# A change to a kernel

A Trainium2 kernel in Tile for eight cores. Each change is traced through the code before it is run; then its result is given, and at the end why.

## The inputs

From the reference program:

~~~python
kernel_name = 'mk_hybrid_d1_jaxref_r4_600c7b'
~~~

The reference program's inputs, by name, type and shape, before any split over the cores:

~~~text
L0_attn_a_x: bfloat16 [8, 512, 256]
L0_attn_a_wq: bfloat16 [256, 256]
L0_attn_a_wk: bfloat16 [256, 256]
L0_attn_a_wv: bfloat16 [256, 256]
L0_attn_a_wo: bfloat16 [256, 256]
L0_attn_a_w1: bfloat16 [256, 704]
L0_attn_a_w2: bfloat16 [704, 256]
L0_attn_a_w3: bfloat16 [256, 704]
L0_attn_a_ln1_g: bfloat16 [256]
L0_attn_a_ln1_b: bfloat16 [256]
L0_attn_a_ln2_g: bfloat16 [256]
L0_attn_a_ln2_b: bfloat16 [256]
L0_attn_b_w_q: bfloat16 [256, 256]
L0_attn_b_w_k: bfloat16 [256, 256]
L0_attn_b_w_v: bfloat16 [256, 256]
L0_attn_b_w_o: bfloat16 [256, 256]
L0_ffn_gate_w: bfloat16 [8, 256]
L0_ffn_fc1_w: bfloat16 [8, 1024, 256]
L0_ffn_fc1_b: bfloat16 [8, 1, 1024]
L0_ffn_fc2_w: bfloat16 [8, 1024, 256]
L0_ffn_fc2_b: bfloat16 [8, 1, 256]
~~~

## The kernel

This version passes the check below.

~~~python
import contextlib
import numpy as np
import ml_dtypes
import concourse.bass as bass
import concourse.tile as tile
from concourse import mybir
from concourse.libnrt import PhysicalAddress, get_dma_mask_from_physical, logical_to_physical_core_id
from concourse.kernels.custom_comms.mesh import tile_mesh_allgather_device
F32 = mybir.dt.float32
BF = mybir.dt.bfloat16
HF = mybir.dt.float16
U32 = mybir.dt.uint32
I32 = mybir.dt.int32
ACT = mybir.ActivationFunctionType
OP = mybir.AluOpType
AX = mybir.AxisListType
EPS = 1e-5
NEG = -1e30
CORES = [list(range(8))]
def input_shard_spec():
    cores = ("core_a", "core_b", "hbm")
    return {"L0_attn_a_x": (cores, None, None), "L0_ffn_fc1_w": (cores, None, None)}
def _tables():
    hd = 16
    freqs = 1.0 / 10000.0 ** (np.arange(0, hd, 2, dtype=np.float32) / hd)
    ang = np.outer(np.arange(512, dtype=np.float32), freqs)
    c, s = np.cos(ang).T, np.sin(ang).T
    rope = np.zeros((128, 512), np.float32)
    for h in range(4):
        for i in range(8):
            rope[32 * h + 2 * i] = c[i]
            rope[32 * h + 2 * i + 1] = c[i]
            rope[32 * h + 16 + 2 * i] = -s[i]
            rope[32 * h + 16 + 2 * i + 1] = s[i]
    i = np.arange(128)[:, None]
    j = np.arange(128)[None, :]
    ninf = np.float32(NEG)
    prev = np.where(j >= i, 0.0, ninf)
    cur = np.where(j <= i, 0.0, ninf)
    allm = np.full((128, 128), ninf)
    mq0 = np.concatenate([allm, cur, prev, cur], 1)
    mq1 = np.concatenate([prev, cur, prev, cur], 1)
    mk = np.concatenate([cur.T, prev.T, cur.T, prev.T], 1)
    masks = np.concatenate([mq0, mq1, mk], 1).astype(ml_dtypes.bfloat16)
    dm = np.zeros((128, 128), np.float32)
    for h in range(4):
        for r in range(16):
            dm[32 * h + r, 32 * h + r] = 1
            dm[32 * h + 16 + r, 32 * h + r] = 1
    ident = np.eye(128, dtype=np.float32)
    triu = np.triu(np.ones((128, 128), np.float32), 1)
    sel = np.zeros((128, 128), np.float32)
    for h in range(4):
        sel[32 * h:32 * h + 16, 32 * h + 16] = 1
    bfc = np.concatenate([ident, dm, triu, np.ones((128, 128)), sel], 1).astype(ml_dtypes.bfloat16)
    onesrow = np.zeros((128, 1), np.float32)
    onesrow[16::32] = 64.0
    rowscale = np.ones((128, 1), np.float32)
    rowscale[16::32] = -1.0 / 128
    rowlift = np.zeros((128, 1), np.float32)
    rowlift[16::32] = 60 * 4 / 64.0
    before = (np.arange(8)[None, :] < np.arange(8)[:, None]).astype(np.float32)
    return rope, masks, bfc, np.concatenate([ident, onesrow, rowscale, rowlift], 1), before
def kernel(tc, ins, outs):
    nc = tc.nc
    PE, V, A, G = nc.tensor, nc.vector, nc.scalar, nc.gpsimd
    rope_np, masks_np, bfc_np, fc_np, before_np = _tables()
    rope_d = nc.inline_tensor(rope_np, name="t_rope")
    masks_d = nc.inline_tensor(masks_np, name="t_masks")
    bfc_d = nc.inline_tensor(bfc_np, name="t_bfc")
    fc_d = nc.inline_tensor(fc_np, name="t_fc")
    before_d = nc.inline_tensor(before_np, name="t_before")
    pid = nc.sync.partition_id()
    with (
        tc.sbuf_pool(name="const", bufs=1) as cp,
        tc.sbuf_pool(name="work", bufs=1) as wp,
        tc.psum_pool(name="psS", bufs=3) as ps_s,
        tc.psum_pool(name="psO", bufs=1) as ps_o,
    ):
        def ct(shape, dt, name):
            return cp.tile(shape, dt, name=name)
        def pss():
            return ps_s.tile([128, 2, 512], F32, name="pss")
        turn = [0]
        def pso(which=None):
            if which is None:
                turn[0] ^= 1
                which = turn[0]
            return ps_o.tile([128, 512], F32, name=f"pso{which}")
        x_sb = ct([128, 4, 256], BF, "x_sb")
        nc.sync.dma_start(out=x_sb[:], in_=ins["L0_attn_a_x"][0].rearrange("(t p) d -> p t d", p=128))
        bfc = ct([128, 5, 128], BF, "bfc")
        nc.scalar.dma_start(out=bfc[:], in_=bfc_d[:, :].rearrange("p (a b) -> p a b", a=5))
        ident, dmat, triu, ones, sel = [bfc[:, i, :] for i in range(5)]
        fc = ct([128, 131], F32, "fc")
        nc.scalar.dma_start(out=fc[:], in_=fc_d[:, :])
        onesrow, rowscale, rowlift = [fc[:, i:i + 1] for i in (128, 129, 130)]
        stage = ct([128, 128], BF, "stage")
        V.memset(stage[:], 0.0)
        rows = {}
        at = 0
        nc.scalar.dma_start(out=stage[0:64, :], in_=ins["L0_ffn_fc1_b"][:, 0, :].rearrange("e (t p) -> (e t) p", p=128))
        nc.scalar.dma_start(out=stage[64:80, :], in_=ins["L0_ffn_gate_w"][:, :].rearrange("e (t p) -> (e t) p", p=128))
        for n, nm in enumerate(("ln1_g", "ln1_b", "ln2_g", "ln2_b")):
            nc.scalar.dma_start(out=stage[80 + 2 * n:82 + 2 * n, :],
                                in_=ins["L0_attn_a_" + nm][:].rearrange("(t p) -> t p", p=128))
        def load_kd(name, src, cols):
            t = ct([128, 2, cols], BF, name)
            nc.sync.dma_start(out=t[:], in_=src[:, :].rearrange("(k p) c -> p k c", p=128))
            return t
        wq = load_kd("wq", ins["L0_attn_a_wq"], 256)
        wk = load_kd("wk", ins["L0_attn_a_wk"], 256)
        wv = load_kd("wv", ins["L0_attn_a_wv"], 256)
        early = wp.tile([128, 2, 8, 512], BF, name="every")
        early = early[:].rearrange("p a b c -> p (a b c)").rearrange("p (a b) -> p a b", a=8)
        fc1n = early[:, 2:4, :].rearrange("p a (t d) -> p (a t) d", t=4)
        fc1t = early[:, 4:6, :].rearrange("p a b -> p (a b)")
        bqn = early[:, 0, :].rearrange("p (g c) -> p g c", g=4)
        bkn = early[:, 1, :].rearrange("p (g c) -> p g c", g=4)
        nc.scalar.dma_start(out=fc1n, in_=ins["L0_ffn_fc1_w"][0].rearrange("(t p) d -> p t d", p=128))
        rope = ct([128, 512], F32, "rope")
        nc.sync.dma_start(out=rope[:], in_=rope_d[:, :])
        masks = ct([128, 3, 512], BF, "masks")
        nc.sync.dma_start(out=masks[:], in_=masks_d[:, :].rearrange("p (a b) -> p a b", a=3))
        wo = load_kd("wo", ins["L0_attn_a_wo"], 256)
        w1 = load_kd("w1", ins["L0_attn_a_w1"], 704)
        w3 = load_kd("w3", ins["L0_attn_a_w3"], 704)
        w2 = ct([128, 6, 256], BF, "w2")
        nc.sync.dma_start(out=w2[:, 0:5, :], in_=ins["L0_attn_a_w2"][0:640, :].rearrange("(t p) c -> p t c", p=128))
        nc.sync.dma_start(out=w2[0:64, 5, :], in_=ins["L0_attn_a_w2"][640:704, :])
        fc2 = [ct([128, 8, 256], BF, f"fc2_{e}") for e in range(8)]
        for e in range(8):
            nc.sync.dma_start(out=fc2[e][:], in_=ins["L0_ffn_fc2_w"][e].rearrange("(t p) d -> p t d", p=128))
        b2 = ct([8, 256], BF, "b2")
        nc.sync.dma_start(out=b2[:], in_=ins["L0_ffn_fc2_b"][:, 0, :])
        V.memset(bqn, 0.0)
        V.memset(bkn, 0.0)
        for h in range(4):
            for t_, nm in ((bqn, "w_q"), (bkn, "w_k")):
                src = ins["L0_attn_b_" + nm][:, :].rearrange("(g h r) c -> h r g c", h=4, r=16)
                nc.sync.dma_start(out=t_[32 * h:32 * h + 16, :, :], in_=src[h])
        bvn = load_kd("bvn", ins["L0_attn_b_w_v"], 256)
        bon = load_kd("bon", ins["L0_attn_b_w_o"], 256)
        before = ct([128, 8], F32, "before")
        nc.sync.dma_start(out=before[:], in_=before_d[bass.ds(pid, 1), :].to_broadcast([128, 8]))
        ident_h = ct([128, 128], HF, "ident_h")
        V.tensor_copy(ident_h[:], ident)
        ident_h = ident_h[:]
        ident_m = ct([128, 128], BF, "ident_m")
        V.tensor_scalar(ident_m[:], ident, 1.0 / 64.0, None, OP.mult)
        ident_m = ident_m[:]
        neghalf = ct([128, 4], F32, "neghalf")
        V.memset(neghalf[:], -0.5)
        def transposes(dst, blocks, evac):
            n = len(blocks)
            done = 0
            while done < n:
                m = min(16, n - done)
                p = pss()
                pb = p[:].rearrange("p a b -> p (a b)").bitcast(BF)
                for i in range(m):
                    PE.transpose(pb[:, i * 128:(i + 1) * 128], blocks[done + i], ident)
                evac(dst[:, done * 128:(done + m) * 128], pb[:, 0:m * 128])
                done += m
        def acopy(o, i):
            A.copy(o, i)
        def vcopy(o, i):
            V.tensor_copy(o, i)
        def ln_stats(src, nm):
            st = wp.tile([128, 4, 6], F32, name="st_" + nm)
            mv = wp.tile([128, 4, 2], F32, name="mv_" + nm)
            for t in range(4):
                V.bn_stats(st[:, t, :], src[:, t, :])
                V.bn_aggr(mv[:, t, :], st[:, t, :])
            return mv
        def rsqrt_eps(v, nm):
            ve = wp.tile([128, 4], F32, name="ve_" + nm)
            V.tensor_scalar(ve[:], v, EPS, None, OP.add)
            r = wp.tile([128, 4], F32, name="r_" + nm)
            G.tensor_tensor(r[:], ve[:], neghalf[:], OP.pow)
            return r
        def normed(dst, src, mv, r):
            for t in range(4):
                V.tensor_scalar(dst[:, t, :], src[:, t, :], mv[:, t, 0:1], r[:, t:t + 1], OP.subtract, OP.mult)
        def to_T(src, evac2, bank=None):
            for k in range(2):
                pb = bank()[:, 0, :].bitcast(HF) if bank else pso()[:].bitcast(HF)
                for t in range(4):
                    PE.transpose(pb[:, t * 128:(t + 1) * 128], src[:, t, k * 128:(k + 1) * 128], ident_h)
                evac2(k, pb[:, 0:512])
        zer = ct([128, 512], BF, "zer")
        G.memset(zer[:], 0.0)
        negms = [ct([128, 4, 4, 32], BF, f"negm{i}") for i in range(2)]
        for t_ in negms:
            G.memset(t_[:], 0.0)
        def attention(nm, q, k, vaug, window, fills, osb=None):
            if osb is None:
                osb = wp.tile([128, 4, 256], HF, name="osb_")
            qa = wp.tile([128, 4, 512], HF, name="qa_")
            chunks = [(g, [hp]) for g in range(4) for hp in range(2)]
            if window:
                chunks = [(0, [0]), (0, [1]), (1, [0, 1]), (2, [0, 1]), (3, [0]), (3, [1])]
            fills = list(fills)
            pos = {}
            pending = []
            def max_unit(c, g, hp, u):
                negm = negms[c % 2]
                p = pss()
                if window:
                    for hh in range(2):
                        PE.matmul(p[:, hh, :], ident, masks[:, u, :], start=True, stop=True)
                    for tt in range(2):
                        t = 2 * u + tt
                        for hh in range(2):
                            r0 = 32 * (2 * hp + hh)
                            lo = max(0, t - 1)
                            w = (t + 1 - lo) * 128
                            PE.matmul(p[:, hh, tt * 256 + 256 - w:tt * 256 + 256],
                                      q[r0:r0 + 32, g, t * 128:(t + 1) * 128],
                                      k[r0:r0 + 32, g, lo * 128:(t + 1) * 128],
                                      start=False, stop=True, skip_group_check=True)
                    V.tensor_reduce(negm[:, 2 * u:2 * u + 2, 2 * hp:2 * hp + 2, 16].rearrange("p t h -> p h t"),
                                    p[:].rearrange("p h (t c) -> p h t c", t=2), AX.X, OP.max, negate=True)
                else:
                    for hh in range(2):
                        r0 = 32 * (2 * hp + hh)
                        PE.matmul(p[:, hh, :], q[r0:r0 + 32, g, u * 128:(u + 1) * 128], k[r0:r0 + 32, g, :],
                                  start=True, stop=True)
                    V.tensor_reduce(negm[:, u, 2 * hp:2 * hp + 2, 16], p[:], AX.X, OP.max, negate=True)
            def max_close(c, g, hps):
                negm = negms[c % 2]
                h0, nh = 2 * hps[0], 2 * len(hps)
                r0, r1 = 32 * h0, 32 * (h0 + nh)
                pn = pso(0)
                if not window:
                    PE.matmul(pn[r0:r1, :], ident_h[:, r0:r1], q[:, g, :], start=True, stop=True)
                for t in range(4):
                    PE.matmul(pn[r0:r1, t * 128:(t + 1) * 128],
                              negm[:, t, h0:h0 + nh, :].rearrange("p a b -> p (a b)"), ident_m,
                              start=window, stop=True, skip_group_check=True)
                if window:
                    V.tensor_tensor(qa[r0:r1, g, :], q[r0:r1, g, :], pn[r0:r1, :], OP.add)
                else:
                    A.copy(qa[r0:r1, g, :], pn[r0:r1, :])
            def exp_unit(g, hp, u):
                p = pss()
                pr = wp.tile([128, 2, 512], HF, name="prob", bufs=6)
                width = 384 if (window and u == 1) else 512
                if window:
                    for hh in range(2):
                        PE.matmul(p[:, hh, 0:width], ident, masks[:, 2, 0:width], start=True, stop=True)
                    for tt in range(2):
                        s = 2 * u + tt
                        w = min(2, 4 - s) * 128
                        for hh in range(2):
                            r0 = 32 * (2 * hp + hh)
                            PE.matmul(p[:, hh, tt * 256:tt * 256 + w], k[r0:r0 + 32, g, s * 128:(s + 1) * 128],
                                      qa[r0:r0 + 32, g, s * 128:s * 128 + w],
                                      start=False, stop=True, skip_group_check=True)
                else:
                    for hh in range(2):
                        r0 = 32 * (2 * hp + hh)
                        PE.matmul(p[:, hh, :], k[r0:r0 + 32, g, u * 128:(u + 1) * 128], qa[r0:r0 + 32, g, :],
                                  start=True, stop=True)
                A.activation(pr[:, :, 0:width], p[:, :, 0:width], ACT.Exp, scale=0.25)
                pending.append(lambda: pv_unit(g, hp, u, pr))
            def pv_unit(g, hp, u, pr):
                if g not in pos:
                    po = pso(1)
                    pos[g] = po[:, 0:272].rearrange("p (t h c) -> p t h c", t=4, h=4)
                    PE.matmul(po[:, 0:272], ident, zer[:, 0:272], start=True, stop=True)
                pov = pos[g]
                for hh in range(2):
                    h = 2 * hp + hh
                    if window:
                        jobs = [(t, s, (s % 2) * 256 + (t - s) * 128)
                                for s in (2 * u, 2 * u + 1) for t in (s, s + 1) if t < 4]
                    else:
                        jobs = [(t, u, t * 128) for t in range(4)]
                    for t, s, off in jobs:
                        PE.matmul(pov[:, t, h, :], pr[:, hh, off:off + 128], vaug[:, s, 4 * g + h, :],
                                  start=False, stop=True, skip_group_check=True)
                if hp == 1 and u == (1 if window else 3):
                    rec = wp.tile([128, 4, 4, 1], F32, name="rec", bufs=2)
                    V.reciprocal(rec[:], pov[:, :, :, 16:17])
                    V.tensor_tensor(osb[:, :, 64 * g:64 * g + 64].rearrange("p t (h c) -> p t h c", h=4),
                                    pov[:, :, :, 0:16], rec[:].to_broadcast([128, 4, 4, 16]), OP.mult)
            eq = []
            close = None
            for c in range(len(chunks) + 1):
                mq = []
                if c < len(chunks):
                    g, hps = chunks[c]
                    mq = [(c, g, hp, u) for hp in hps for u in range(2 if window else 4)]
                n = 0
                while mq or eq or close:
                    if mq:
                        max_unit(*mq.pop(0))
                        n += 1
                    late = []
                    if close and (n >= 1 or not mq):
                        max_close(*close)
                        cc, cg, chps = close
                        late = [(cg, hp, u) for hp in chps for u in range(2 if window else 4)]
                        close = None
                    if eq:
                        exp_unit(*eq.pop(0))
                    eq += late
                    if fills:
                        fills.pop(0)()
                    while len(pending) > 2:
                        pending.pop(0)()
                    if not mq and c < len(chunks) and not close:
                        break
                if c < len(chunks):
                    close = (c,) + chunks[c]
            for f in fills:
                f()
            while pending:
                pending.pop(0)()
            return osb
        def project_out(osb, wo_, nm):
            oT = wp.tile([128, 2, 512], HF, name="oT_")
            to_T(osb, lambda k, pb: A.copy(oT[:, k, :], pb))
            p = pss()
            pv = p[:].rearrange("p a (b c) -> p (a b) c", b=2)
            for t in range(4):
                for k in range(2):
                    PE.matmul(pv[:, t, :], oT[:, k, t * 128:(t + 1) * 128], wo_[:, k, :], start=(k == 0), stop=(k == 1))
            return pv
        def vproj(xT, w, nm):
            vaug = wp.tile([128, 4, 16, 17], HF, name="vaug_")
            G.memset(vaug[:, :, :, 16:17], 1.0)
            p = pss()
            pv = p[:].rearrange("p a (b c) -> p (a b) c", b=2)
            for t in range(4):
                for k in range(2):
                    PE.matmul(pv[:, t, :], xT[:, k, t * 128:(t + 1) * 128], w[:, k, :], start=(k == 0), stop=(k == 1))
            for t in range(4):
                A.copy(vaug[:, t, :, 0:16], pv[:, t, :].rearrange("p (h c) -> p h c", h=16))
            return vaug
        def pad_w(src, nm):
            t = ct([128, 2, 16, 32], BF, nm)
            for k in range(2):
                s = src[:, k, :].rearrange("p (h c) -> p h c", h=16)
                G.tensor_copy(t[:, k, :, 0:16], s)
                s2 = src[:, k, :].rearrange("p (h i two) -> p h i two", h=16, two=2)
                d2 = t[:, k, :, 16:32].rearrange("p h (i two) -> p h i two", two=2)
                G.tensor_copy(d2[:, :, :, 0], s2[:, :, :, 1])
                G.tensor_copy(d2[:, :, :, 1], s2[:, :, :, 0])
            return t
        mv = ln_stats(x_sb, "a")
        var = mv[:, :, 1]
        ve2 = wp.tile([128, 2, 4], F32, name="ve2")
        V.tensor_scalar(ve2[:, 0, :], var, EPS, None, OP.add)
        V.tensor_scalar(ve2[:, 1, :], var, 1.0 + EPS, EPS * EPS, OP.mult, OP.add)
        neg8 = wp.tile([128, 8], F32, name="neg8")
        V.memset(neg8[:], -0.5)
        r12 = wp.tile([128, 2, 4], F32, name="r12")
        G.tensor_tensor(r12[:].rearrange("p a b -> p (a b)"), ve2[:].rearrange("p a b -> p (a b)"), neg8[:], OP.pow)
        r1, r2 = r12[:, 0, :], r12[:, 1, :]
        wqp = pad_w(wq, "wqp")
        wkp = pad_w(wk, "wkp")
        xa = wp.tile([128, 4, 256], HF, name="xa")
        normed(xa, x_sb, mv, r2)
        pt = pss()
        ptb = pt[:].rearrange("p a b -> p (a b)").bitcast(BF)
        PE.transpose(ptb[:, 0:128], stage[:], ident)
        svec = ct([128, 128], F32, "svec")
        V.tensor_copy(svec[:], ptb[:, 0:128])
        gateT = ct([128, 2, 8], BF, "gateT")
        V.tensor_copy(gateT[:], svec[:, 64:80].rearrange("p (e k) -> p k e", k=2))
        xaT = wp.tile([128, 2, 512], HF, name="xaT")
        def scaled_T(dst, at):
            def evac(k, pb):
                if k:
                    A.activation(dst[:, k, :], pb, ACT.Identity, bias=svec[:, at + 2 + k:at + 3 + k],
                                 scale=svec[:, at + k:at + k + 1])
                else:
                    V.tensor_scalar(dst[:, k, :], pb, svec[:, at + k:at + k + 1], svec[:, at + 2 + k:at + 3 + k],
                                    OP.mult, OP.add)
            return evac
        to_T(xa, scaled_T(xaT, 80))
        qa_ = wp.tile([128, 4, 512], HF, name="q_a")
        ka_ = wp.tile([128, 4, 512], HF, name="k_a")
        rtmp = {}
        def raw(g):
            p = pss()
            for i, w in enumerate((wqp, wkp)):
                for k in range(2):
                    PE.matmul(p[:, i, :], w[:, k, 4 * g:4 * g + 4, :].rearrange("p a b -> p (a b)"), xaT[:, k, :],
                              start=(k == 0), stop=(k == 1))
            rtmp[g] = wp.tile([128, 2, 512], HF, name="rtmp", bufs=2)
            V.tensor_tensor(rtmp[g][:], p[:], rope[:].unsqueeze(1).to_broadcast([128, 2, 512]), OP.mult)
        def rot(g):
            p = pss()
            for i in range(2):
                PE.matmul(p[:, i, :], dmat, rtmp[g][:, i, :], start=True, stop=True)
            A.copy(qa_[:, g, :], p[:, 0, :])
            A.activation(ka_[:, g, :], p[:, 1, :], ACT.Identity, bias=onesrow)
        raw(0)
        raw(1)
        rot(0)
        va = vproj(xaT, wv, "a")
        rot(1)
        osb = attention("a", qa_, ka_, va, True,
                        [lambda: raw(2), lambda: rot(2), lambda: raw(3), lambda: rot(3)])
        ln0 = ct([128, 4, 256], F32, "ln0")
        normed(ln0, x_sb, mv, r1)
        pw = project_out(osb, wo, "a")
        hres = ct([128, 4, 256], F32, "hres")
        for t in range(4):
            V.tensor_tensor(hres[:, t, :], pw[:, t, :], ln0[:, t, :], OP.add)
        transposes(fc1t, [fc1n[:, i // 2, (i % 2) * 128:(i % 2) * 128 + 128] for i in range(16)], acopy)
        fc1a = ct([128, 8, 2048], BF, "fc1a")
        tile_mesh_allgather_device(tc, fc1a[:], fc1t, "R p f -> S p R f", replica_groups=CORES)
        fc1 = [fc1a[:, e, :].rearrange("p (a b) -> p a b", a=16) for e in range(8)]
        bqT = ct([128, 2, 4, 128], BF, "bqT")
        bkT = ct([128, 2, 4, 128], BF, "bkT")
        bvT = ct([128, 2, 2, 128], BF, "bvT")
        boT = ct([128, 2, 2, 128], BF, "boT")
        for t_, n_, ng in ((bqT, bqn, 4), (bkT, bkn, 4), (bvT, bvn, 2), (boT, bon, 2)):
            transposes(t_[:].rearrange("p a b c -> p (a b c)"),
                       [n_[:, g, k * 128:(k + 1) * 128] for k in range(2) for g in range(ng)], acopy)
        mv = ln_stats(hres, "f")
        r = rsqrt_eps(mv[:, :, 1], "f")
        pf = pss()
        pfv = pf[:].rearrange("p a (b c) -> p (a b) c", b=2)
        for i in range(2):
            PE.matmul(pf[:, i, :], ident, zer[:], start=True, stop=True)
        xf = wp.tile([128, 4, 256], HF, name="xa")
        normed(xf, hres, mv, r)
        xfT = wp.tile([128, 2, 512], HF, name="xaT")
        to_T(xf, scaled_T(xfT, 84))
        xres = ct([128, 4, 256], F32, "xres")
        G.tensor_tensor(xres[:], hres[:], x_sb[:], OP.add)
        hg = wp.tile([128, 6, 512], BF, name="H", bufs=2)
        def down_f(ht):
            m = 128 if ht < 5 else 64
            for t in range(4):
                PE.matmul(pfv[:, t, :], hg[0:m, ht, t * 128:(t + 1) * 128], w2[0:m, ht, :],
                          start=False, stop=True, skip_group_check=True)
        for ht in range(6):
            m = 128 if ht < 5 else 64
            p = pss()
            for i, w in enumerate((w1, w3)):
                for k in range(2):
                    PE.matmul(p[0:m, i, :], w[:, k, ht * 128:ht * 128 + m], xfT[:, k, :], start=(k == 0), stop=(k == 1))
            th = wp.tile([128, 512], F32, name="th", bufs=2)
            A.activation(th[0:m, :], p[0:m, 0, :], ACT.Tanh, scale=0.5)
            up = wp.tile([128, 512], BF, name="up", bufs=2)
            A.copy(up[0:m, :], p[0:m, 1, :])
            u = wp.tile([128, 512], BF, name="u", bufs=2)
            V.scalar_tensor_tensor(u[0:m, :], th[0:m, :], 1.0, p[0:m, 0, :], OP.add, OP.mult)
            V.tensor_tensor(hg[0:m, ht, :], u[0:m, :], up[0:m, :], OP.mult)
            if ht:
                down_f(ht - 1)
        down_f(5)
        x1 = ct([128, 4, 256], F32, "ln0")
        for t in range(4):
            V.scalar_tensor_tensor(x1[:, t, :], pfv[:, t, :], 0.5, xres[:, t, :], OP.mult, OP.add)
        lt8 = ct([128, 8, 8], F32, "lt8")
        G.memset(lt8[:], 1.0)
        G.affine_select(out=lt8[:], in_=lt8[:], pattern=[[1, 8], [-1, 8]], compare_op=OP.is_gt, fill=0.0, base=0,
                        channel_multiplier=0)
        iota = ct([128, 1024], HF, "iota")
        G.iota(iota[:], [[1, 1024]], base=0, channel_multiplier=0, allow_small_or_imprecise_dtypes=True)
        iota8 = ct([128, 4, 8], F32, "iota8")
        G.iota(iota8[:], [[0, 4], [1, 8]], base=0, channel_multiplier=0, allow_small_or_imprecise_dtypes=True)
        rhs2 = ct([128, 2, 4, 2], HF, "rhs2")
        G.iota(rhs2[:, :, :, 0], [[0, 2], [128, 4]], base=0, channel_multiplier=1, allow_small_or_imprecise_dtypes=True)
        engs = (mybir.EngineType.PE, mybir.EngineType.Activation, mybir.EngineType.DVE)
        shape = {eng: [eng.shape_register(i) for i in range(8)] for eng in (PE, A, V)}
        def moe(xin, nm, done=None):
            mv = ln_stats(xin, "m" + nm)
            r = rsqrt_eps(mv[:, :, 1], "m" + nm)
            xn = wp.tile([128, 4, 256], F32, name="xn")
            hi = wp.tile([128, 4, 256], HF, name="xa")
            lo = wp.tile([128, 4, 256], HF, name="osb_")
            nmr = wp.tile([128, 4], F32, name="nmr")
            V.scalar_tensor_tensor(nmr[:], mv[:, :, 0], -1.0, r[:], OP.mult, OP.mult)
            normed(xn, xin, mv, r)
            for t in range(4):
                A.activation(hi[:, t, :], xin[:, t, :], ACT.Identity, bias=nmr[:, t:t + 1], scale=r[:, t:t + 1])
            for t in range(4):
                V.tensor_tensor(lo[:, t, :], xn[:, t, :], hi[:, t, :], OP.subtract)
            xT = wp.tile([128, 2, 512], HF, name="xaT")
            to_T(hi, lambda k, pb: A.copy(xT[:, k, :], pb))
            xlo = wp.tile([128, 2, 512], HF, name="oT_")
            to_T(lo, lambda k, pb: V.tensor_copy(xlo[:, k, :], pb), pss)
            pl = pso()
            for t in range(4):
                for i, src in enumerate((xT, xlo)):
                    for k in range(2):
                        PE.matmul(pl[:, t * 8:t * 8 + 8], src[:, k, t * 128:(t + 1) * 128], gateT[:, k, :],
                                  start=(i + k == 0), stop=(i + k == 2))
            lg = wp.tile([128, 4, 8], F32, name="lg")
            V.tensor_copy(lg[:], pl[:, 0:32].rearrange("p (t e) -> p t e", t=4))
            mx = wp.tile([128, 4, 8], F32, name="mx")
            ix = wp.tile([128, 4, 8], U32, name="ix")
            for t in range(4):
                V.max(mx[:, t, :], lg[:, t, :])
            for t in range(4):
                V.max_index(ix[:, t, :], mx[:, t, :], lg[:, t, :])
            ixf = wp.tile([128, 4, 8], F32, name="ixf")
            V.tensor_copy(ixf[:], ix[:])
            mk = wp.tile([128, 2, 4, 8], F32, name="mk")
            mkb = wp.tile([128, 2, 4, 8], BF, name="mkb")
            for j in range(2):
                V.tensor_tensor(mkb[:, j, :, :], iota8[:], ixf[:, :, j:j + 1].to_broadcast([128, 4, 8]), OP.is_equal)
            A.copy(mk[:], mkb[:])
            pcnt = pso()
            for t in range(4):
                PE.matmul(pcnt[:, 0:16], ones, mkb[:, :, t, :], start=(t == 0), stop=(t == 3))
            pc = pso()
            pcv = pc[:, 0:64].rearrange("p (j t e) -> p j t e", j=2, t=4)
            PE.matmul(pc[:, 0:64], triu, mkb[:].rearrange("p j t e -> p (j t e)"), start=True, stop=True)
            for s in range(1, 4):
                PE.matmul(pcv[:, :, s:4, :], ones, mkb[:, :, 0:4 - s, :], start=False, stop=True, skip_group_check=True)
            cnt = wp.tile([128, 2, 8], F32, name="cnt" + nm)
            V.tensor_copy(cnt[:].rearrange("p j e -> p (j e)"), pcnt[:, 0:16])
            allc = wp.tile([128, 8, 16], F32, name="allc" + nm)
            tile_mesh_allgather_device(tc, allc[:], cnt[:].rearrange("p j e -> p (j e)"), "R p f -> S p R f",
                                       replica_groups=CORES)
            loc = wp.tile([128, 2, 4, 8], F32, name="loc")
            A.copy(loc[:], pcv)
            tot = wp.tile([128, 8], F32, name="tot")
            V.tensor_tensor(tot[:], cnt[:, 0, :], cnt[:, 1, :], OP.add)
            ltot = wp.tile([128, 8, 8], F32, name="ltot")
            V.tensor_tensor(ltot[:], lt8[:], tot[:].unsqueeze(1).to_broadcast([128, 8, 8]), OP.mult)
            base = wp.tile([128, 2, 8], F32, name="base")
            V.tensor_reduce(base[:, 0, :], ltot[:], AX.X, OP.add)
            V.tensor_tensor(base[:, 1, :], base[:, 0, :], cnt[:, 0, :], OP.add)
            ci = wp.tile([1, 16], I32, name="ci" + nm)
            V.tensor_scalar(ci[0:1, 0:8], tot[0:1, :], 1.0, None, OP.max)
            V.tensor_copy(ci[0:1, 8:16], base[0:1, 0, :])
            sl = wp.tile([128, 2, 4, 8], F32, name="sl")
            for j in range(2):
                V.tensor_tensor(sl[:, j, :, :], loc[:, j, :, :],
                                base[:, j, :].unsqueeze(1).to_broadcast([128, 4, 8]), OP.add)
            V.tensor_tensor(sl[:], sl[:], mk[:], OP.mult)
            slot = wp.tile([128, 2, 4, 1], F32, name="slot")
            V.tensor_reduce(slot[:, :, :, 0], sl[:], AX.X, OP.add)
            _, vals = nc.values_load_multi_w_load_instructions(
                ci[0:1, 0:16], engines=engs, min_val=0, max_val=1024,
                skip_runtime_bounds_check_because="counts of 512 tokens with two experts each, clamped from below")
            for eng in (PE, A, V):
                for i in range(0, 8, 4):
                    eng.move_shape([shape[eng][e] for e in range(i, i + 4)], [[(1, vals[e])] for e in range(i, i + 4)])
            big = wp.tile([128, 2, 8, 512], BF, name="every")
            bigf = big[:].rearrange("p a b c -> p (a b c)")
            xc = bigf[:, 0:3072].rearrange("p (k s) -> p k s", k=2)
            yc = bigf[:, 3072:6144].rearrange("p (k s) -> p k s", k=2)
            ys = bigf[:, 6144:8192].rearrange("p (s d) -> p s d", s=8)
            G.memset(xc[:, :, 1024:1536], 0.0)
            hot = [wp.tile([128, 2, 1024], HF, name=n) for n in ("q_a", "k_a", "qa_", "xn")]
            px = [pss(), pss()]
            for t in range(4):
                for j in range(2):
                    V.tensor_scalar(hot[t][:, j, :], iota[:], slot[:, j, t, :], None, OP.is_equal)
                srcs = [hot[t][:, 0, :], hot[t][:, 1, :]]
                if t >= 1:
                    both = wp.tile([128, 1024], HF, name="prob", bufs=6)
                    V.tensor_tensor(both[:], srcs[0], srcs[1], OP.add)
                    srcs = [both[:]]
                for k in range(2):
                    for i, sc_ in enumerate(srcs):
                        for h in range(2):
                            PE.matmul(px[k][:, h, :], hi[:, t, k * 128:(k + 1) * 128], sc_[:, h * 512:(h + 1) * 512],
                                      start=(t == 0 and i == 0), stop=(t == 3))
            for k in range(2):
                A.copy(xc[:, k, 0:512], px[k][:, 0, :])
                V.tensor_copy(xc[:, k, 512:1024], px[k][:, 1, :])
            ge = wp.tile([128, 4, 8], F32, name="ge")
            geT = wp.tile([8, 512], BF, name="geT")
            gm = [wp.tile([128, 2, 512], HF, name=n, bufs=2) for n in ("rtmp", "rtmp", "th", "th")]
            sc = wp.tile([128, 8, 2], F32, name="sc")
            def gates():
                gt = wp.tile([128, 2, 4], F32, name="gt")
                dlt = wp.tile([128, 4], F32, name="dlt")
                V.tensor_tensor(dlt[:], mx[:, :, 1], mx[:, :, 0], OP.subtract)
                A.activation(dlt[:], dlt[:], ACT.Exp)
                V.tensor_scalar(gt[:, 0, :], dlt[:], 1.0, None, OP.add)
                V.reciprocal(gt[:, 0, :], gt[:, 0, :])
                V.tensor_tensor(gt[:, 1, :], dlt[:], gt[:, 0, :], OP.mult)
                tmpc = wp.tile([128, 16, 8], F32, name="tmpc")
                V.tensor_tensor(tmpc[:], allc[:].rearrange("p r f -> p f r"),
                                before[:].unsqueeze(1).to_broadcast([128, 16, 8]), OP.mult)
                offs = wp.tile([128, 2, 8], F32, name="offs")
                V.tensor_reduce(offs[:].rearrange("p a b -> p (a b)"), tmpc[:], AX.X, OP.add)
                V.tensor_reduce(tot[:], allc[:, :, 0:8].rearrange("p r f -> p f r"), AX.X, OP.add)
                V.tensor_tensor(offs[:, 1, :], offs[:, 1, :], tot[:], OP.add)
                for j in range(2):
                    V.tensor_tensor(loc[:, j, :, :], loc[:, j, :, :],
                                    offs[:, j, :].unsqueeze(1).to_broadcast([128, 4, 8]), OP.add)
                V.scalar_tensor_tensor(loc[:].rearrange("p a b c -> p (a b c)"), loc[:].rearrange("p a b c -> p (a b c)"),
                                       1024.0, mk[:].rearrange("p a b c -> p (a b c)"), OP.is_lt, OP.mult)
                for j in range(2):
                    V.tensor_tensor(loc[:, j, :, :], loc[:, j, :, :],
                                    gt[:, j, :].unsqueeze(2).to_broadcast([128, 4, 8]), OP.mult)
                gv = wp.tile([128, 2, 4], F32, name="gv")
                V.tensor_reduce(gv[:], loc[:], AX.X, OP.add)
                V.tensor_copy(rhs2[:, :, :, 1], gv[:])
                geb = wp.tile([128, 4, 8], BF, name="geb")
                V.tensor_tensor(geb[:], loc[:, 0, :, :], loc[:, 1, :, :], OP.add)
                pg = pss()
                pgb = pg[:].rearrange("p a b -> p (a b)").bitcast(BF)
                for t in range(4):
                    PE.transpose(pgb[0:8, t * 128:(t + 1) * 128], geb[:, t, :], ident)
                V.tensor_copy(geT[:], pgb[0:8, 0:512])
                pi = pss()
                for s in range(8):
                    for t in range(4):
                        for j in range(2):
                            PE.matmul(pi[:, 0, 2 * s:2 * s + 2], hot[t][:, j, s * 128:(s + 1) * 128], rhs2[:, j, t, :],
                                      start=(t + j == 0), stop=(t == 3 and j == 1))
                V.tensor_copy(sc[:].rearrange("p s c -> p (s c)"), pi[:, 0, 0:16])
            def gate_rows(s):
                G.tensor_scalar(gm[s // 2][:, s % 2, :], iota[:, 0:512], sc[:, s, 0:1], sc[:, s, 1:2], OP.is_equal, OP.mult)
            def fetch(e):
                xe = wp.tile([128, 2, 512], BF, name=("osb_", "oT_")[e % 2])
                V.tensor_copy(xe[:], xc[:, :, bass.ds(vals[8 + e], 512)])
                return xe
            def up(e, xe):
                sp, sa, sv = shape[PE][e], shape[A][e], shape[V][e]
                H = wp.tile([128, 8, 512], BF, name="H", bufs=2)
                for hp in range(4):
                    p = pss()
                    for i in range(2):
                        for k in range(2):
                            PE.matmul(p[:, i, :].shape_from_register(sp), fc1[e][:, 2 * (2 * hp + i) + k, :],
                                      xe[:, k, :].shape_from_register(sp), start=(k == 0), stop=(k == 1))
                    for i in range(2):
                        ht = 2 * hp + i
                        bias = svec[:, e * 8 + ht:e * 8 + ht + 1]
                        if ht in (0, 2, 4, 6, 7):
                            A.activation(H[:, ht, :].shape_from_register(sa), p[:, i, :].shape_from_register(sa),
                                         ACT.Relu, bias=bias)
                        else:
                            V.tensor_scalar(H[:, ht, :].shape_from_register(sv), p[:, i, :].shape_from_register(sv),
                                            bias, 0.0, OP.add, OP.max)
                return H
            def down(e, H):
                sp = shape[PE][e]
                for k in range(2):
                    py = pys[k]
                    for ht in range(8):
                        PE.matmul(py[:].shape_from_register(sp), fc2[e][:, ht, k * 128:(k + 1) * 128],
                                  H[:, ht, :].shape_from_register(sp), start=(ht == 0), stop=(ht == 7))
                    (A.copy if k else V.tensor_copy)(yc[:, k, bass.ds(vals[8 + e], 512)], py[:])
            pys = [pso(0), pso(1)]
            for py in pys:
                PE.matmul(py[:], ident, zer[:], start=True, stop=True)
            xes = {0: xc[:, :, 0:512], 1: fetch(1)}
            hs = {0: up(0, xes[0])}
            for e in range(8):
                if e + 2 < 8:
                    xes[e + 2] = fetch(e + 2)
                if e + 1 < 8:
                    hs[e + 1] = up(e + 1, xes[e + 1])
                if e == 1:
                    gates()
                if 3 <= e < 7:
                    gate_rows(2 * e - 6)
                    gate_rows(2 * e - 5)
                down(e, hs[e])
            for q in range(4):
                ptb = pss()[:].rearrange("p a b -> p (a b)").bitcast(BF)
                for i in range(2):
                    for k in range(2):
                        PE.transpose(ptb[:, i * 256 + k * 128:i * 256 + k * 128 + 128],
                                     yc[:, k, (2 * q + i) * 128:(2 * q + i + 1) * 128], ident)
                (A.copy if q % 2 else V.tensor_copy)(ys[:, 2 * q:2 * q + 2, :].rearrange("p s d -> p (s d)"), ptb[:, 0:512])
            acc = None if done else ct([128, 4, 256], F32, "hres")
            for t in range(4):
                o = pso()[:, 0:256]
                PE.matmul(o, geT[:, t * 128:(t + 1) * 128], b2[:], start=True, stop=False)
                for s in range(8):
                    PE.matmul(o, gm[s // 2][:, s % 2, t * 128:(t + 1) * 128], ys[:, s, :], start=False, stop=(s == 7))
                V.tensor_tensor(done(t) if done else acc[:, t, :], o, xin[:, t, :], OP.add)
            return acc
        x2 = moe(x1, "1")
        mv = ln_stats(x2, "b")
        r = rsqrt_eps(mv[:, :, 1], "b")
        xb = wp.tile([128, 4, 256], HF, name="xa")
        normed(xb, x2, mv, r)
        xbT = wp.tile([128, 2, 512], HF, name="xaT")
        to_T(xb, lambda k, pb: V.tensor_copy(xbT[:, k, :], pb))
        qb_ = wp.tile([128, 4, 512], HF, name="q_a")
        kb_ = wp.tile([128, 4, 512], HF, name="k_a")
        osb = wp.tile([128, 4, 256], HF, name="osb_")
        qab = wp.tile([128, 4, 512], HF, name="qa_")
        den = wp.tile([128, 4, 4, 4], F32, name="den")
        sqs = {}
        def prep_b(g):
            p = pss()
            for i, w in enumerate((bqT, bkT)):
                for k in range(2):
                    PE.matmul(p[:, i, :], w[:, k, g, :], xbT[:, k, :], start=(k == 0), stop=(k == 1))
            (A.copy if g < 2 else V.tensor_copy)(qb_[:, g, :], p[:, 0, :])
            V.tensor_scalar(kb_[:, g, :], p[:, 1, :], onesrow, None, OP.add)
            sq = wp.tile([128, 2, 512], BF, name="rtmp", bufs=2)
            V.tensor_tensor(sq[:, 0, :], qb_[:, g, :], qb_[:, g, :], OP.mult)
            V.tensor_tensor(sq[:, 1, :], kb_[:, g, :], kb_[:, g, :], OP.mult)
            sqs[g] = sq
        def bound_b(g):
            sq = sqs[g]
            p2 = pss()
            PE.matmul(p2[:, 1, :], sel, sq[:, 1, :], start=True, stop=True)
            PE.matmul(p2[:, 0, :], ident_h, qb_[:, g, :], start=True, stop=False)
            PE.matmul(p2[:, 0, :], sel, sq[:, 0, :], start=False, stop=True)
            km = wp.tile([128, 1], F32, name="km", bufs=2)
            V.tensor_reduce(km[:], p2[:, 1, :], AX.X, OP.max)
            kb2 = wp.tile([128, 1], F32, name="kb2", bufs=2)
            V.tensor_scalar(kb2[:], km[:], -1.0 / 128, rowlift, OP.mult, OP.add)
            if g == 0:
                A.activation(qab[:, g, :], p2[:, 0, :], ACT.Identity, bias=kb2[:], scale=rowscale)
            else:
                V.tensor_scalar(qab[:, g, :], p2[:, 0, :], rowscale, kb2[:], OP.mult, OP.add)
        pend = []
        def exp_b(g, hp, u, po):
            p = pss()
            pr = wp.tile([128, 2, 512], BF, name="prob", bufs=6)
            for hh in range(2):
                r0 = 32 * (2 * hp + hh)
                PE.matmul(p[:, hh, :], kb_[r0:r0 + 32, g, u * 128:(u + 1) * 128], qab[r0:r0 + 32, g, :],
                          start=True, stop=True)
            A.activation(pr[:], p[:], ACT.Exp, scale=0.25)
            pend.append(lambda: pv_b(g, hp, u, pr, po))
        def pv_b(g, hp, u, pr, po):
            pov = po[:, 0:272].rearrange("p (t h c) -> p t h c", t=4, h=4)
            if hp == 0 and u == 0:
                PE.matmul(po[:, 0:272], ident, zer[:, 0:272], start=True, stop=True)
            for hh in range(2):
                h = 2 * hp + hh
                for t in range(4):
                    PE.matmul(pov[:, t, h, :], pr[:, hh, t * 128:(t + 1) * 128], vb[:, u, 4 * g + h, :],
                              start=False, stop=True, skip_group_check=True)
            if hp == 1 and u == 3:
                V.tensor_scalar(den[:, g, :, :], pov[:, :, :, 16], 1e-30, None, OP.max)
                rec = wp.tile([128, 4, 4, 1], F32, name="rec", bufs=2)
                V.reciprocal(rec[:, :, :, 0], den[:, g, :, :])
                V.tensor_tensor(osb[:, :, 64 * g:64 * g + 64].rearrange("p t (h c) -> p t h c", h=4),
                                pov[:, :, :, 0:16], rec[:].to_broadcast([128, 4, 4, 16]), OP.mult)
        prep_b(0)
        vb = vproj(xbT, bvT[:].rearrange("p a b c -> p a (b c)"), "b")
        bound_b(0)
        for g in range(4):
            po = pso(g % 2)
            for i in range(8):
                exp_b(g, i // 4, i % 4, po)
                if g < 3 and i == 1:
                    prep_b(g + 1)
                if g < 3 and i == 4:
                    bound_b(g + 1)
                while len(pend) > 2:
                    pend.pop(0)()
        while pend:
            pend.pop(0)()
        low = wp.tile([128, 64], BF, name="low")
        V.tensor_scalar(low[:], den[:].rearrange("p g t h -> p (g t h)"), 2e-30, None, OP.is_le)
        plow = pso()
        PE.matmul(plow[0:1, 0:64], ones[:, 0:1], low[:], start=True, stop=True)
        lowf = wp.tile([1, 1], F32, name="lowf")
        V.tensor_reduce(lowf[:], plow[0:1, 0:64], AX.X, OP.add)
        lowi = wp.tile([1, 1], I32, name="lowi")
        V.tensor_copy(lowi[:], lowf[:])
        nlow = nc.values_load(lowi[0:1, 0:1], min_val=0, max_val=8192,
                              skip_runtime_bounds_check_because="a count of 128 x 64 flags")
        x3 = ct([128, 4, 256], F32, "xres")
        def close_b():
            pw = project_out(osb, boT[:].rearrange("p a b c -> p a (b c)"), "b")
            for t in range(4):
                V.tensor_tensor(x3[:, t, :], pw[:, t, :], x2[:, t, :], OP.add)
        close_b()
        with tc.If(nlow > 0):
            attention("b", qb_, kb_, vb, False, [], osb)
            close_b()
        every = fc1a[:].rearrange("p e c -> p (e c)")[:, 0:8192].rearrange("p (t r d) -> p t r d", t=4, r=8)
        mine = [wp.tile([128, 256], BF, name="u%d" % t) for t in range(4)]
        def route(arm):
            rank = arm.logical % 8
            node = arm.node_id_4
            here = arm.pa.phys
            there = logical_to_physical_core_id(arm.logical - rank, node, trn_type="TRN2")
            return rank, PhysicalAddress.from_phys(there, node_id=node), get_dma_mask_from_physical(here, there)
        moe(x3, "2", lambda t: mine[t][:])
        with tc.collective(replica_groups=CORES, shared_outs=[fc1a[:]], sems=4) as cc:
            for arm in tc.SwitchCoreId([mybir.EngineType.Pool, mybir.EngineType.SP], n=256):
                rank, pa, mask = route(arm)
                if rank:
                    for t in range(4):
                        cc.remote_dma(every[:, t, rank, :], mine[t][:], remote_sem=cc.sems[t], pid=pa.pnc,
                                      routing_id=pa.rid, dma_engine_mask=mask)
                    continue
                chip = [logical_to_physical_core_id(arm.logical + r, arm.node_id_4, trn_type="TRN2")
                        for r in range(8)]
                arrivals = sum(get_dma_mask_from_physical(c, chip[0]).bit_count() for c in chip[1:])
                cc.wait_entry_barrier(synchronizes=[fc1a[:]])
                for t in range(4):
                    rows = outs[0][:, t * 128:t * 128 + 128, :].rearrange("r p d -> p r d")
                    nc.sync.dma_start(out=rows[:, 0, :], in_=mine[t][:])
                    cc.wait_inc(cc.sems[t], arrivals, acquire=[every[:, t]])
                    nc.sync.dma_start(out=rows[:, 1:8, :], in_=every[:, t, 1:8, :])
~~~

## The check

Each version is built for the chip and then run in the instruction-level simulator with its race detector on. The run must end, and the outputs must be finite and agree with the reference within bounds. A version can fail by a data race, a semaphore race, a deadlock, NaN or inf, wrong values, a read of memory that it has not written, or a refusal by the build. The simulator fills memory that was never written with NaN and refuses most reads of bytes that still belong to an earlier tile. Tile gives a tile its slot at its first write; tiles of one tag take their slots in the order in which the code first writes them, while other ready work may be reordered; a deadlock over slots is found when the kernel is built.

## Change 1, to the kernel above

~~~diff
--- before.py
+++ after.py
@@ -174,10 +174,8 @@
                 V.bn_aggr(mv[:, t, :], st[:, t, :])
             return mv
         def rsqrt_eps(v, nm):
-            ve = wp.tile([128, 4], F32, name="ve_" + nm)
-            V.tensor_scalar(ve[:], v, EPS, None, OP.add)
             r = wp.tile([128, 4], F32, name="r_" + nm)
-            G.tensor_tensor(r[:], ve[:], neghalf[:], OP.pow)
+            G.tensor_scalar(r[:], v, EPS, -0.5, OP.add, OP.pow)
             return r
         def normed(dst, src, mv, r):
             for t in range(4):
~~~

### Trace

1. The diff has one hunk, in `rsqrt_eps`. It removes the tile `ve_<nm>` ([128,4] F32, pool `work`) and the Vector `tensor_scalar` that added EPS. It replaces the GpSimd `tensor_tensor(r, ve, neghalf, OP.pow)` by `G.tensor_scalar(r[:], v, EPS, -0.5, OP.add, OP.pow)`. Buffers touched: `mv_<nm>` (now read by GpSimd), `r_<nm>` (written as before), `neghalf` (loses its reader). No PSUM bank, explicit semaphore or loop index changes.

2. Callers. `rsqrt_eps(mv[:, :, 1], "f")`, `"m" + nm` for nm "1" and "2", and `"b"`: four calls. The first layer norm does not use it; it has `ve2`, `neg8` and its own `G.tensor_tensor(... OP.pow)`. So tags `ve_f`, `ve_m1`, `ve_m2`, `ve_b` vanish, and `r_f`, `r_m1`, `r_m2`, `r_b` stay, each written once with bufs=1. Space only shrinks.

3. Is the new operand legal for GpSimd? `v` is `mv[:, :, 1]`, where `mv = wp.tile([128, 4, 2], F32, ...)` lies in the SBUF pool `work`. It is a [128,4] view with element step 2, start offset 4 bytes, aligned to fp32. The partition dimension is 128 with a one-row step. GpSimd cannot reach PSUM, but neither operand is there. The step of 8 bytes is within the 8-byte fetch unit the Trainium skill's GPSIMD page names as the speed cliff, and legality is not touched by it.

4. Does a two-op `tensor_scalar` with immediates exist on GpSimd? The kernel already has `G.tensor_scalar(gm[s // 2][:, s % 2, :], iota[:, 0:512], sc[:, s, 0:1], sc[:, s, 1:2], OP.is_equal, OP.mult)`, two ops with pointer scalars. Immediates appear on Vector as `V.tensor_scalar(ve2[:, 1, :], var, 1.0 + EPS, EPS * EPS, OP.mult, OP.add)`. The argument order (out, in, scalar1, scalar2, op0, op1) matches the new line. Pow on GpSimd is used with a tensor exponent in the retained `r12` line. Whether pow as op1 of a GpSimd tensor_scalar meets a build check is not stated by the Trainium skill; the printed lines show the form and the ALU op each accepted on this engine.

5. Arithmetic. Before: ve = v + 1e-5 in fp32, then ve ** -0.5. After: (v + 1e-5) ** -0.5 in one instruction, op0 then op1. If the operands of pow were reversed the result would be (-0.5)**x, a NaN; the scalar is the second operand in the other uses, as with `OP.subtract` in `normed`, where `src - mean` is required and the passing code depends on it. So base is v + EPS, exponent -0.5. The variance is nonnegative, so the base is at least about 1e-5 and r is at most about 316; finite. Any fp32 rounding of the intermediate is equal or finer than a stored fp32.

6. Synchronisation. Writer of `v`: four `V.bn_aggr(mv[:, t, :], st[:, t, :])` on Vector. Formerly the reader was Vector too, then a cross-engine hop to GpSimd through `ve`. Now GpSimd reads `mv` directly: a RAW dependency across engines, recorded from the tile access of `mv` and given a wait on the last bn_aggr. Later readers of `r` (Vector `normed`, Scalar `scale=r[:, t:t + 1]`, `nmr`) wait on GpSimd as before. `mv` names are distinct ("mv_f", "mv_m1", "mv_b", "mv_m2"), each first written once, so no slot of `mv` is recycled under the GpSimd read.

7. Leftovers. `neghalf` is still allocated and written by `V.memset(neghalf[:], -0.5)` but never read. Does an unread const tile break release or slots? It has its own tag in `cp` with bufs=1; its release depends only on the memset. A written, unread tile is harmless here.

8. GpSimd queue neighbours. Around "f" come `G.tensor_tensor(xres...)` and earlier `G.memset(vaug...)`; around moe, the iotas and `G.memset(xc[:, :, 1024:1536], 0.0)`. The new op only waits for Vector bn_aggr, earlier than the old wait on the Vector add. No cycle arises. Each Q7 core reads its own 16 partitions, so no cross-core reading enters.

9. Weighing. The riskiest new access is GpSimd's direct read of `mv[:, :, 1]`, closed by the tracked dependency on `V.bn_aggr(mv[:, t, :], ...)`. The residual risk is a build refusal of pow in a GpSimd tensor_scalar, against which the printed `G.tensor_scalar` and `OP.pow` uses speak. The forecast is that the version passes.

Verdict before the run: it passes the check (chance of passing: 90 in 100).

### Result

The version was refused by the build.

~~~text
AssertionError: tensor_scalar on nc.gpsimd: op0=add and op1=pow must each be one of bypass, add, subtract, mult, max, min, is_equal, is_gt, is_ge, is_le, is_lt, the Pool engine's TENSOR_SCALAR op set (neuron-cc: NCC_IXCG966 "Instruction engine check failed (Pool)"; a bit-vector op pair is a Vector-engine-only form there, NCC_IBIR766). not_equal and the bit-vector ops run on nc.vector.tensor_scalar; divide, pow, mod and abs_max on neither engine's tensor_scalar
~~~

## Trying a fix

The message refuses the one line that change 1 added, `G.tensor_scalar(r[:], v, EPS, -0.5, OP.add, OP.pow)`: op0=add is in the Pool engine's TENSOR_SCALAR op set, op1=pow is not, and Vector's `tensor_scalar` does not take pow either. The kernel's other `G.tensor_scalar`, in `gate_rows`, uses `is_equal` and `mult`, both in the set. The older code took pow only through `G.tensor_tensor`, as the line for `r12` still does. No other printed line gives pow to a `tensor_scalar`. The repair has to supply the power by `G.tensor_tensor` with `neghalf` as exponent. The add of EPS can stay on GpSimd and write `r` itself, so `ve_<nm>` and the Vector add remain removed, which merely restoring the old lines would lose.

~~~diff
--- before.py
+++ after.py
@@ -176,5 +176,6 @@
         def rsqrt_eps(v, nm):
             r = wp.tile([128, 4], F32, name="r_" + nm)
-            G.tensor_scalar(r[:], v, EPS, -0.5, OP.add, OP.pow)
+            G.tensor_scalar(r[:], v, EPS, None, OP.add)
+            G.tensor_tensor(r[:], r[:], neghalf[:], OP.pow)
             return r
         def normed(dst, src, mv, r):
~~~

Add alone is in the named op set, and pow goes back to the form the build accepted. The arithmetic is again v + EPS in fp32, then the power -0.5. The new point is the in-place update of `r`: both GpSimd instructions cover the same 128 partitions and elements, and Tile orders the read after the write. No space is added and `neghalf` has its reader again. What remains is a small risk that GpSimd refuses `None` as second scalar. Chance of passing: 95 in 100.

The patched version passed the check.

The run confirms that the build takes the add with `None` as second scalar, the in-place pow and GpSimd's direct read of `mv`; the patched version was not run on a chip. The patch cures the fault for the check. It gives up the single fused instruction, but `ve_<nm>` and the Vector add stay removed. The add could also run on Vector and write `r`, at the price of keeping that Vector instruction. The try's "has to" is too strong: for a reciprocal square root the Trainium skill's page "ScalarE: Activation LUTs" names VectorE's reciprocal followed by a `Sqrt` activation, a way that needs no pow and was not run here.

## Why change 1 failed

The rule comes from the build's message: each ALU op of a GpSimd `tensor_scalar` has to belong to that instruction's own op set, and acceptance of an op in `tensor_tensor` does not carry over. Before the change, EPS was added by a one-op `tensor_scalar` on Vector, and the power stood in a GpSimd `tensor_tensor` whose exponent came from the `neghalf` tile, so no `tensor_scalar` held a pow.

On a chip. The build refuses this version, so no program exists and nothing reaches a chip.

The trace in hindsight. Step 4 went wrong. It put the right question, then closed with "the printed lines show the form and the ALU op each accepted on this engine." That let two separate acceptances stand for a third: `G.tensor_scalar` is printed only with `OP.is_equal, OP.mult`, and `OP.pow` only in `G.tensor_tensor`. No line pairs them. Step 9 rested on the same join, while naming the refusal as a residual risk.

The printed code gave a hint: all pow work goes through `G.tensor_tensor`, with `neghalf` and `neg8` filled with -0.5 just to serve as a tensor exponent. That detour suggests that the scalar form was unavailable, though it does not prove it; the message gives the op list.

Steps 3 and 6, on GpSimd's direct read of `mv[:, :, 1]`, hold: the patched version keeps that read and passes. Step 7 called the memset of the unread `neghalf` harmless; no run tests that, since the patched version reads the tile again.

To carry over. When a change puts an ALU op into a `tensor_scalar` on GpSimd, whether moved from `tensor_tensor`, moved from another engine or new, check each of op0 and op1 against that instruction's own op set: by the message, pow is in neither GpSimd's nor Vector's `tensor_scalar`. A constant tile kept only as a tensor exponent is a reason to suspect this.
